# Two transformer layers with grouped-query attention and feed-forward blocks

A Trainium2 kernel in raw Bass, and a series of changes to it. Each change is traced through the code, then its result is given.

`program_order` builds one list, `order`, of steps for the start, for 32 attention units (two layers, four batches, four head groups) and for the end, and every engine's block walks this list and issues its own part of each step. In a unit the PE computes transposed scores (`st`), the Scalar engine takes their exponential into `probs`, GpSimd masks it in layer 1, the PE multiplies by `v_sb` into PSUM bank 6 (`pv`), and the Vector engine transposes and normalizes (`norm`). Projection, feed-forward and weight-split work fills the remaining time, with weights and activations split into a high and a low part for three-term matmuls. `nc.sync` stores the q and k projections to DRAM scratch and loads them back into `q_sb`, a ring of three units, and `k_sb`. Counting semaphores such as `st_filled`, `exp_done`, `pv_done`, `staged` and `q_loaded` order the engines against each other.

## The inputs

The reference program's inputs, by name, type and shape:

~~~text
L0_attn_x: float32 [4, 256, 512]
L0_attn_Wq: float32 [512, 512]
L0_attn_Wk: float32 [128, 512]
L0_attn_Wv: float32 [128, 512]
L0_attn_Wo: float32 [512, 512]
L0_ffn_W1: float32 [512, 2048]
L0_ffn_fc1_bias: float32 [2048]
L0_ffn_W2: float32 [2048, 512]
L0_ffn_fc2_bias: float32 [512]
L1_attn_w_qkv: float32 [768, 512]
L1_attn_b_qkv: float32 [768]
L1_attn_w_dense: float32 [512, 512]
L1_attn_b_dense: float32 [512]
L1_ffn_w12: float32 [1024, 512]
L1_ffn_b12: float32 [1024]
L1_ffn_w3: float32 [512, 512]
L1_ffn_b3: float32 [512]
~~~

## The kernel

This version passes the check below. Parts that the changes do not touch are left out, as marked.

~~~python
from contextlib import ExitStack
import numpy as np
import concourse.bass as bass
from concourse import mybir
F32 = mybir.dt.float32
F32R = mybir.dt.float32r
BF16 = mybir.dt.bfloat16
I32 = mybir.dt.int32
ALU = mybir.AluOpType
ACT = mybir.ActivationFunctionType
AX = mybir.AxisListType
P = 128
B, T, D = 4, 256, 512
HD = 16
NH, NKV = 32, 8
REP = NH // NKV
KT = D // P
QKV = (NH + 2 * NKV) * HD
S = 4
UH = NH // S
TT = T // P
NT = B * TT
LU = B * S
UNITS = 2 * LU
ROWS = 96
MROW = 96
EPS = 1e-5
SCALES = (1.0 / 4.0, 1.0 / 16.0)
MASKED = -1e38
GUESS = 0x5F3759DF
CHUNKS = (2048 // P, 512 // P)
PIECE = 512
RAW = 4
MT_SLOT = 5
RING = 3
ST_BANKS = (0, 1)
WORK_BANKS = (2, 3, 4, 5, 7)
PV_BANK = 6
HID = 4
HT = 4
COST = {"up": 681, "down": 681, "wo": 693, "qkv": 363, "xn": 440, "v": 220, "st": 233, "m": 235, "mt": 110, "pv": 995}
def halves(x):
    return {"up": 4, "down": 2, "wo": 4, "qkv": 8}.get(x[0], 1)
def parts(x):
    return [("part", x, p) for p in range(halves(x) - 1)] + [x]
def slot_of(n):
    return n % RING
def half_tiles(L, h):
    ns = sorted((B * L + 2 * h, B * L + 2 * h + 1), key=slot_of)
    return [TT * (n % B) + t for n in ns for t in range(TT)]
def cost(x):
    return COST.get((x[1] if x[0] == "part" else x)[0], 0)
def spread(slots, fill, weights):
    total = sum(map(cost, fill)) + sum(cost(x) for slot in slots for x in slot)
    done, k, upto = 0.0, 0, 0.0
    for slot, w in zip(slots, weights):
        upto += total * w / sum(weights)
        done += sum(map(cost, slot))
        while k < len(fill) and (cost(fill[k]) == 0 or done + cost(fill[k]) / 2 <= upto):
            slot.append(fill[k])
            done += cost(fill[k])
            k += 1
    slots[-1] += fill[k:]
    return slots
def followers(x):
    if x[0] == "xn":
        return [(1, ("drain", x))]
    if x[0] == "qkv" and direct(x):
        return [(1, ("drain", x)), (1, ("store",) + x[1:])]
    if x[0] == "qkv":
        return [(1, ("drain", x)), (2, ("turn", x)), (4, ("round", x)), (4, ("store",) + x[1:])]
    if x[0] == "up" and x[1] == 0 and x[2] % 2 == 1:
        c = x[2]
        if c == 1:
            return [(0, ("hidden", 0, 0)), (0, ("hidden", 0, 1)), (10, ("hidden_lo", 0, 0)), (11, ("hidden_lo", 0, 1))]
        return [(0, ("hidden", 0, c - 1)), (0, ("hidden", 0, c)), (1, ("hidden_lo", 0, c - 1)), (2, ("hidden_lo", 0, c))]
    if x[0] == "up" and x[1] == 1:
        c = x[2]
        if x[3] == 0:
# ... lines 80 to 86 left out
def with_followers(slots):
    due = [[] for _ in range(len(slots) + 5)]
    o = []
    for g, slot in enumerate(slots):
        head = [k for k, x in enumerate(slot) if x[0] in ("st", "m", "mt", "mrow")]
        cut = head[-1] + 1 if head else 0
        for x in slot[:cut] + due[g] + slot[cut:]:
# ... lines 94 to 97 left out
                else:
                    due[g + d].append(y)
    for left in due[len(slots):]:
        o += left
    return o
def split(L, what, *ks):
    return [("split", L, what, k) for k in ks]
def start_slots():
    o = [[("stats", 0, 0), ("root", 0, 0), ("rstd", 0, 0), ("ln", 0)] + split(0, "attn", 4, 5)]
    o += [[("xn", 0, 0), ("xn", 0, 1)] + split(0, "attn", 0, 1)]
    o += [[("stats", 0, 1), ("root", 0, 1), ("rstd", 0, 1), ("ln", 1)]]
    o += [parts(("qkv", 0, 2)) + split(0, "attn", 2, 3)]
    o += [parts(("qkv", 0, 0))]
    o += [[("xn", 1, 0), ("xn", 1, 1)] + split(0, "up", 0, 1)]
    o += [parts(("qkv", 0, 1)) + [("v", 0)]]
    o += [parts(("up", 0, 0, 0)) + [("fill", 0)], parts(("up", 0, 1, 0))]
    ms = spread([[("m", 0, i)] for i in range(8)], parts(("qkv", 1, 2)), [1] * 8)
    later = parts(("qkv", 1, 0))
    ms += spread([[("m", 1, i)] for i in range(4)], later, [1] * 4)
    ms[1].append(("fill", 1))
    ms[4].append(("fill", 2))
    ms[7].append(("mrow", 0))
    ms[8] += [("mt", 0), ("load_q", 2)]
    ms[9] += split(0, "up", 2, 3)
    ms[10] += split(0, "down", 0, 1)
    return o + ms
def unit_slots(u):
    L, v = divmod(u, LU)
    n, s = divmod(u, S)
    b = n - B * L
    slots = [[("st", u, i)] for i in range(8)]
    for i in range(8):
        if i < 4 and u + 1 < UNITS:
            slots[i].append(("m", u + 1, i + 4))
        if i >= 4 and u + 2 < UNITS:
            slots[i].append(("m", u + 2, i - 4))
        if i == MT_SLOT and u + 1 < UNITS:
            slots[i] += [("mt", u + 1), ("mrow", u + 1)]
    if s == 2 and n + 1 < 2 * B:
        slots[0].insert(0, ("load_k", n + 1, 0))
    if s == 0 and n > 0:
        slots[0].insert(0, ("load_k", n, 1))
    if 0 < u < UNITS - 2:
        slots[0].insert(0, ("load_q", u + 2))
    if u > 0:
        slots[1].append(("pv", u - 1, 1))
        slots[2].append(("norm", u - 1, 0))
        slots[3] += [("norm", u - 1, 1), ("norm", u - 1, 2)]
        slots[4].append(("norm", u - 1, 3))
        slots[5].append(("ctx", u - 1))
    slots[5].append(("pv", u, 0))
    if s == 0 and n > 0:
        slots[2].append(("v", n))
    fill = []
    if u < LU - 1:
        p = u + 1
        fill += parts(("up", 0, 2 * p, 0)) + parts(("up", 0, 2 * p + 1, 0))
    else:
        c, j = divmod(u - (LU - 1), 2)
        if c < 2 * CHUNKS[1]:
            fill += parts(("up", 1, c, j))
    if u < 2:
        slots[2].append(("load_x", 2 + u))
    if u in (1, 3):
        c = 2 + u // 2
        slots[2].append(("stats", 0, c, 0))
        slots[3].append(("stats", 0, c, 1))
        for j in range(3):
            slots[4 + j].append(("newton", 0, c, j))
    if u == 1:
        slots[5].append(("load_bias",))
    if u == 2:
        slots[6].append(("bias",))
    if s == 0 and B <= n + 2 < 2 * B:
        c = n + 2 - B
        slots[2].append(("stats", 1, c, 0))
        slots[4].append(("stats", 1, c, 1))
        for j in range(3):
            slots[5 + j].append(("newton", 1, c, j))
    if s == 3 and n + 2 < 2 * B:
        for c in ((0, 1, 2) if n == 0 else (n + 2,)):
            slots[2 if n else 2 * c].append(("plus", c // B, TT * (c % B)))
            slots[4 if n else 2 * c + 1].append(("plus", c // B, TT * (c % B) + 1))
    if s == 2 and n + 2 < 2 * B:
        slots[2].append(("ln", n + 2))
        slots[4].append(("xn", n + 2, 0))
        slots[5].append(("xn", n + 2, 1))
    if u < LU:
        fill += [x for t in range(HT) for x in parts(("down", 0, u, t))]
    else:
        q, t = divmod(v - 3, 4)
        if 0 <= q < CHUNKS[1] - 1:
            fill += parts(("down", 1, q, t))
        if u == UNITS - 1:
            for t, i in enumerate((2, 3, 5, 6)):
                slots[i] += parts(("down", 1, q, t))
    if s == 3 and n + 2 < 2 * B:
        k = 4 if u == LU - 1 else len(fill)
        fill[k:k] = parts(("qkv", n + 2, 2))
    if s == 0 and 0 < n < 2 * B - 1:
        fill += parts(("qkv", n + 1, 0))
    if s == 2 and n + 1 < 2 * B:
        fill += parts(("qkv", n + 1, 1))
    if s == 1 and n > 0:
        k = 8 if u < LU else 0
        fill = fill[:k] + parts(("wo", n - 1, 0)) + parts(("wo", n - 1, 1)) + fill[k:]
    if u < LU - 2:
        slots[4] += split(0, "up", 2 * u + 4, 2 * u + 5)
    if 0 < u < LU:
        slots[1] += split(0, "down", 2 * u, 2 * u + 1)
    if u < S:
        slots[7] += split(0, "attn", 6 + u)
    if LU - 6 <= u < LU - 3:
        k = (2, 0, 1)[u - (LU - 6)]
        slots[7] += split(1, "attn", 2 * k, 2 * k + 1)
    if u in (LU + 1, LU + 2):
        k = 6 + 2 * (u - LU - 1)
        slots[3] += split(1, "attn", k)
        slots[7] += split(1, "attn", k + 1)
    if u == LU - 2:
        slots[5] += split(1, "up", 0, 1)
    if u >= LU and v < CHUNKS[1] * 4 - 2:
        slots[5] += split(1, "up", v + 2)
    if u >= LU and v % 4 == 2:
        slots[6] += split(1, "down", 2 * (v // 4), 2 * (v // 4) + 1)
    return spread(slots, fill, WEIGHTS[L])
WEIGHTS = ((1, 1, 1, 1.3, 1.3, 1, 1, 1), (1, 1, 1, 1.3, 1.3, 1, 1, 1))
def end_slots():
    u, n = UNITS - 1, 2 * B - 1
    a, b = parts(("wo", n, 0)), parts(("wo", n, 1))
    return [[("pv", u, 1), ("norm", u, 0), ("norm", u, 1), ("norm", u, 2), ("norm", u, 3), ("ctx", u)] + a[:3] + b[:3], a[3:] + b[3:]]
def program_order():
    slots = start_slots()
    for u in range(UNITS):
        slots += unit_slots(u)
    o = with_followers(slots + end_slots())
    for tile in range(NT):
        k = max(k for k, x in enumerate(o) if adds_to(x) == (1, tile))
        rows = [j for j, x in enumerate(o) if j > k and x[0] == "mrow"]
        o.insert((rows[0] if rows else k) + 1, ("out", tile))
    return o
def adds_to(x):
    if x[0] == "wo":
        return x[1] // B, TT * (x[1] % B) + x[2]
    if x[0] == "plus":
        return x[1], x[2]
    if x[0] == "add":
        L, p, t = x[1:]
        return L, half_tiles(L, 2 * p // CHUNKS[L])[t]
    return None
# ... lines 248 to 265 left out
def direct(x):
    return x[0] == "qkv" and x[1] < B
def emptied_by(step):
    if step[0] in ("m", "mt", "v", "wo") or step[0] == "qkv" and not direct(step):
        return step
    if step[0] == "drain" and (step[1][0] == "xn" or direct(step[1])):
        return step[1]
    if step[0] == "add":
        return ("down",) + step[1:]
    if step[0] == "gate":
        return "up", 1, step[1], 0
    if step[0] == "hidden":
        return ("up",) + step[1:] + (step[1],)
    return None
def low_on_dve(x):
    return x[1] == 1 or x[2] != "up" or x[3] >= 24
def numbered(order, *kinds):
    return {x: k for k, x in enumerate(x for x in order if x[0] in kinds)}
def build(nc, x_in, attn_w, up_w, down_w, up_b, qkv_b, out_b, rope, out):
# ... lines 285 to 313 left out
    qscr = nc.dram_tensor("q_parts", (2 * B, S, 2 * HD, UH * T), F32, kind="Internal").ap()
    kscr = nc.dram_tensor("k_parts", (2 * B, 4, HD, NKV * T), F32, kind="Internal").ap()
    with ExitStack() as ctx:
        def sb(name, shape, dt=F32):
            return ctx.enter_context(nc.sbuf_tensor(name, shape, dt))
        def sem(name):
            return ctx.enter_context(nc.semaphore(name))
        banks = ctx.enter_context(nc.psum_tensor("banks", [P, 8, 512], F32))
        x_res = sb("x_res", [P, NT, D])
        w_qkv = sb("w_qkv", [P, 2, 3, KT, 2 * P], F32R)
        w_out = sb("w_out", [P, 2, S, D], F32R)
        raw = sb("raw", [P, RAW, PIECE])
        w_up = sb("w_up", [P, 2, 2, PIECE], F32R)
        w_down = sb("w_down", [P, 2, 2, PIECE], F32R)
        hid = sb("hid", [P, HID, 2, 512], F32R)
        hid_f = sb("hid_f", [P, 2, 512])
        xn = sb("xn", [P, TT, D])
        xnT = sb("xnT", [P, RING, 2, KT, T], F32R)
        q_sb = sb("q_sb", [P, RING, UH, T], F32R)
        k_sb = sb("k_sb", [P, NKV, T], F32R)
        v_t = sb("v_t", [P, 2, T])
        v_sb = sb("v_sb", [P, TT, NKV, 2 * HD])
        stage = sb("stage", [P, 2, 2, 2, T], F32R)
        probs = sb("probs", [P, 8, 512])
        neg_max = sb("neg_max", [P, S, UH, TT])
        max_t = sb("max_t", [TT * UH, 2, P], F32R)
        o_tok = sb("o_tok", [P, 2 * T])
        o_rec = sb("o_rec", [P, 16])
        o_div = sb("o_div", [P, T])
        o_t = sb("o_t", [P, T])
        ctxT = sb("ctxT", [P, 2, S, T], F32R)
        qkv_v = sb("qkv_v", [P, 2, T])
        rot_a = sb("rot_a", [P, 2, T])
        rot_b = sb("rot_b", [P, 2, T])
        table = sb("table", [P, 2, T])
        bias_qkv = sb("bias_qkv", [P, QKV // P])
        bias_up = sb("bias_up", [P, 24])
        bias_out = sb("bias_out", [P, 2, D])
        ident = sb("ident", [P, P])
# ... lines 353 to 407 left out
        out_done = sem("out_done")
        def st_index(u, i):
            return 8 * u + i
        def unit(u):
            n, s = divmod(u, S)
            return n, s, s // 2
        def wait_stored(eng, k):
            eng.wait_ge(staged[k % 2], 32 * (k // 2))
        def wait_stage_free(eng, k):
            if k == 2:
                eng.wait_ge(first_k, 64)
            elif k == 3:
                for j in range(2):
                    eng.wait_ge(first_q[j], 64)
            elif k > 3:
                wait_stored(eng, k - 2)
        def wait_fill_read(eng, x):
            if x[0] == "qkv" and not direct(x):
                eng.wait_ge(wk_copied, cp[x] + 1)
            elif x[0] == "up" and x[1] == 1 and x[3] == 0:
                eng.wait_ge(gate_done, x[2] + 1)
            elif x[0] == "up":
                eng.wait_ge(full_done, hids["hidden", x[1], x[2]] + 1)
            else:
                eng.wait_ge(wk_emptied, em[x] + 1)
        def wait_low_part(eng, x):
            if x in lo_dve:
                eng.wait_ge(lo_split_dve, lo_dve[x] + 1)
            else:
                eng.wait_ge(lo_split_pool, lo_pool[x] + 1)
        def wait_tile_sum(eng, x):
            if x[0] == "plus":
                eng.wait_ge(plus_done, pls[x] + 1)
            else:
                eng.wait_ge(wk_emptied, em[x if x[0] == "wo" else ("down",) + x[1:]] + 1)
        def wait_pair_used(eng, c_pair):
            eng.wait_ge(wk_filled, wk[("down",) + c_pair + (HT - 1,)] + 1)
        def chunk_at(k):
            return (0, k) if k < 2 * CHUNKS[0] else (1, k - 2 * CHUNKS[0])
        def stat_tiles(x):
            return range(TT * x[2], TT * x[2] + TT)
        def piece(L, what, k):
            if what == "attn":
                if k < 6:
                    to = [w_qkv[:, h, k // 2, 2 * (k % 2):2 * (k % 2) + 2, :].rearrange("p k n -> p (k n)") for h in range(2)]
                else:
                    to = [w_out[:, h, k - 6, :] for h in range(2)]
                return attn_w[L][:, k * PIECE:(k + 1) * PIECE], to
            if what == "up":
                c, j = (k, 0) if L == 0 else divmod(k, 2)
                slot = k % 2
                return up_w[L][c % CHUNKS[L]][:, j * PIECE:(j + 1) * PIECE], [w_up[:, slot, h, :] for h in range(2)]
            return down_w[L][k % CHUNKS[L]], [w_down[:, k % 2, h, :] for h in range(2)]
# ... lines 461 to 473 left out
        IDENT, K_ZERO, ONES_V, ALL_MADE, EARLY = 3, 4, 5, 8, 6
        block = ctx.enter_context(nc.Block())
        @block.sync
        def _(sp_):
            def load_x(b):
                sp_.dma_start(x_res[:, TT * b:TT * b + TT, :],
                              x_in[b].rearrange("(t p) d -> p t d", p=P)).then_inc(x_loaded[b], 16)
# ... lines 481 to 486 left out
            for x in order:
# ... lines 488 to 490 left out
                if x[0] == "store":
# ... lines 492 to 514 left out
                    else:
                        for j in range(2):
                            dst = kscr[n].rearrange("(h e) d (g t) -> e (d g) h t", e=2, g=NKV)[j]
                            sp_.dma_start(dst, stage[:, k % 2, :, 0, :].bitcast(F32)).then_inc(staged[k % 2], 16)
                if x[0] == "load_q":
                    u = x[1]
                    n, s, f = unit(u)
                    k = stg[("store", n, f)]
                    wait_stored(sp_, k)
                    if u >= RING:
                        sp_.wait_ge(st_filled, st_index(u - RING, 7) + 1)
                    for e in range(2):
                        sp_.dma_start(q_sb[32 * e:32 * e + 32, u % RING, :, :].rearrange("p g t -> p (g t)").bitcast(F32),
                                      qscr[n, s]).then_inc(q_loaded[u % RING], 16)
                if x[0] == "load_k":
                    _, n, f = x
                    k = stg[("store", n, 2)]
                    wait_stored(sp_, k)
                    if n:
                        sp_.wait_ge(st_filled, st_index(S * (n - 1) + 2 * f + 1, 7) + 1)
                    g = slice(4 * f * T, (4 * f + 4) * T)
                    sp_.dma_start(k_sb[0:4 * HD, 4 * f:4 * f + 4, :].rearrange("p g t -> p (g t)").bitcast(F32),
                                  kscr[n].rearrange("q d x -> (q d) x")[:, g]).then_inc(k_loaded[f], 16)
                if x[0] == "mrow":
                    u = x[1]
                    sp_.wait_ge(wk_emptied, em[("mt", u)] + 1)
                    if u >= RING:
                        sp_.wait_ge(st_filled, st_index(u - RING, 7) + 1)
                    sp_.dma_start(q_sb[MROW:MROW + 1, u % RING, :, :].rearrange("o h t -> o (h t)").bitcast(F32),
                                  max_t[:, u % 2, :].bitcast(F32)).then_inc(m_loaded[u % RING], 16)
                if x[0] == "load_x":
                    load_x(x[1])
                if x[0] == "out":
                    tile = x[1]
                    wait_tile_sum(sp_, final[1, tile])
                    sp_.dma_start(out[tile // TT, (tile % TT) * P:(tile % TT) * P + P, :],
                                  x_res[:, tile, :]).then_inc(out_done, 16)
            sp_.wait_ge(out_done, 16 * NT)
        @block.gpsimd
        def _(pool):
            pieces = [x for x in order if x[0] == "split"]
            def load(k):
                if k >= RAW:
                    wait_low_part(pool, pieces[k - RAW])
                src, _ = piece(*pieces[k][1:])
                pool.dma_start(raw[:, k % RAW, :], src).then_inc(raw_loaded[k % RAW], 16)
            nc.gpsimd.memset(zero[:, :], 0.0).then_inc(made, 1)
# ... lines 562 to 565 left out
            pool.wait_ge(made, 2)
            nc.gpsimd.affine_select(out=ident[:, :], in_=ident[:, :], compare_op=ALU.not_equal, fill=1.0,
                                    base=0, pattern=[[-1, P]], channel_multiplier=1).then_inc(made, 1)
            pool.wait_ge(made, IDENT)
# ... lines 570 to 581 left out
            pool.wait_ge(made, ALL_MADE - 1)
            nc.gpsimd.affine_select(out=mask_qk[:, P:], in_=mask_qk[:, P:], compare_op=ALU.is_ge, fill=MASKED,
                                    base=0, pattern=[[-1, P]], channel_multiplier=1).then_inc(made, 1)
            pool.wait_ge(made, ALL_MADE)
            done = [(made, ALL_MADE)]
            def in_order():
                pool.wait_ge(*done[0])
            for x in order:
# ... lines 590 to 592 left out
                    if x in lo_pool:
                        _, to = piece(*x[1:])
                        pool.wait_ge(hi_split, k + 1)
                        in_order()
                        nc.gpsimd.tensor_tensor(to[1], raw[:, k % RAW, :], to[0].bitcast(F32),
                                                ALU.subtract).then_inc(lo_split_pool, 1)
                        done[0] = (lo_split_pool, lo_pool[x] + 1)
                    if k == EARLY + 1:
                        pool.wait_ge(first_q[0], 64)
                        for j in range(RAW):
                            load(EARLY + 2 + j)
                    elif EARLY + 2 <= k and k + RAW < len(pieces) or k in (EARLY - RAW, EARLY - RAW + 1):
                        load(k + RAW)
                if x[0] == "st" and x[1] >= LU:
                    _, u, i = x
                    tri = probs[:, i, 0:512 if i < 4 else 2 * P].rearrange("p (r t) -> p r t", r=2)[:, :, 0:P]
                    pool.wait_ge(exp_done, st_index(u, i) + 1)
                    in_order()
                    nc.gpsimd.affine_select(out=tri, in_=tri, compare_op=ALU.is_ge, fill=0.0, base=0,
                                            pattern=[[0, 2], [1, P]], channel_multiplier=-1).then_inc(mask_done, 1)
                    done[0] = (mask_done, st_index(u - LU, i) + 1)
                if x[0] == "bias":
                    pool.wait_ge(bias_loaded, 48)
                    in_order()
                    nc.gpsimd.tensor_tensor(bias_out[:, 1, :], bias_out[:, 1, :], bias_more, ALU.add).then_inc(bias_summed, 1)
                    done[0] = (bias_summed, 1)
                if x[0] == "plus":
                    _, L, tile = x
                    n, t = B * L + tile // TT, tile % TT
                    pool.wait_ge(ln_done, TT * n + t + 1)
                    if add_before[x]:
# ... lines 624 to 658 left out
        def _(pe):
            def work(x):
                if before[x]:
                    wait_fill_read(pe, before[x])
                return bank_of[x]
            def three(out_ap, lhs, rhs, first, stop, **kw):
                for j, (a, b_) in enumerate(((0, 0), (1, 0), (0, 1))):
                    mm = nc.tensor.matmul(out_ap, lhs(a), rhs(b_), start=first and j == 0, stop=stop and j == 2, **kw)
                return mm
            pe.wait_ge(made, IDENT)
            for step in order:
# ... lines 670 to 673 left out
                def mine(groups):
                    w = len(groups) // count
                    return groups[part * w:part * w + w]
# ... lines 677 to 683 left out
                if x[0] == "qkv":
                    _, n, pair = x
                    k = work(x) if opens else bank_of[x]
                    if opens:
                        pe.wait_ge(wk_emptied, em[("xn", n, 1)] + 1)
                        wait_low_part(pe, ("split", n // B, "attn", 2 * pair + 1))
                    for j, c in mine([(j, c) for j in range(2) for c in range(KT)]):
# ... lines 691 to 725 left out
                if x[0] == "mt":
# ... lines 727 to 729 left out
                    pe.wait_ge(wk_emptied, em[("m", u, 7)] + 1)
                    nc.tensor.transpose(banks[0:TT * UH, k, 0:P], neg_max[:, s, :, :].rearrange("p h t -> p (h t)"),
                                        ident[:, :]).then_inc(wk_filled, 1)
                if x[0] == "st":
                    _, u, i = x
                    n, s, f = unit(u)
                    t, g = divmod(i, 4)
                    k = st_index(u, i)
                    bank_k = ST_BANKS[k % 2]
                    if k >= 2:
                        pe.wait_ge(exp_done, k - 1)
# ... lines 741 to 744 left out
                    keys = k_sb[0:MROW + 1, 4 * f + g, t * P:t * P + P]
                    bank = banks[:, bank_k, :].rearrange("p (r t) -> p r t", r=2)
                    if n < B or t == 0:
                        mm = nc.tensor.matmul(bank, keys, q_sb[0:MROW + 1, u % RING, 2 * g:2 * g + 2, :], start=True, stop=True)
                    else:
                        later = banks[:, bank_k, 0:2 * P].rearrange("p (r t) -> p r t", r=2)
                        mm = nc.tensor.matmul(later, keys, q_sb[0:MROW + 1, u % RING, 2 * g:2 * g + 2, P:], start=True, stop=True)
                    mm.then_inc(st_filled, 1)
                if x[0] == "pv":
                    _, u, t = x
                    n, s, f = unit(u)
                    if n < B:
                        pe.wait_ge(exp_done, st_index(u, 4 * t + 3) + 1)
                    else:
                        pe.wait_ge(mask_done, st_index(u - LU, 4 * t + 3) + 1)
                    if t == 0 and u:
                        pe.wait_ge(o_turned, u)
                    if t == 0 and s == 0:
                        pe.wait_ge(wk_emptied, em[("v", n)] + 1)
                    for g in range(4):
                        o = banks[32 * g:32 * g + 32, PV_BANK, :]
                        p_ = probs[:, 4 * t + g, :]
                        if n >= B and t == 1:
                            o = o.rearrange("p (r t) -> p r t", r=2)[:, :, P:2 * P]
                            p_ = p_[:, 0:2 * P].rearrange("p (r t) -> p r t", r=2)
                        mm = nc.tensor.matmul(o, v_sb[:, t, 4 * f + g, :], p_, start=t == 0, stop=t == 1,
                                              skip_group_check=True)
                    mm.then_inc(pv_done, 1)
                if x[0] == "wo":
                    _, n, t = x
                    k = work(x) if opens else bank_of[x]
                    pe.wait_ge(ctx_lo, S * n + part + 1)
                    if opens:
                        wait_low_part(pe, ("split", n // B, "attn", 9))
                    for s in mine(range(S)):
                        mm = three(banks[:, k, :], lambda h: ctxT[:, h, s, t * P:t * P + P],
                                   lambda h: w_out[:, h, s, :], s == 0, s == S - 1)
                    if closes:
                        mm.then_inc(wk_filled, 1)
                if x[0] == "up":
                    _, L, c, j = x
                    n0, n1 = sorted((B * L + 2 * (c // CHUNKS[L]), B * L + 2 * (c // CHUNKS[L]) + 1), key=slot_of)
# ... lines 787 to 789 left out
                    if opens:
                        wait_low_part(pe, ("split", L, "up", c if L == 0 else 2 * c + j))
                        for n in (n0, n1):
                            pe.wait_ge(wk_emptied, em[("xn", n, 1)] + 1)
                    for q in mine(range(KT)):
                        mm = three(banks[:, k, :].rearrange("p (n t) -> p n t", n=2),
                                   lambda e: w_up[:, slot, e, q * P:q * P + P],
                                   lambda e: xnT[:, a:b_ + 1:b_ - a, e, q, :], q == 0, q == KT - 1)
# ... lines 798 to 813 left out
        def _(act):
            for x in order:
                if x[0] == "split":
                    k = sp[x]
                    _, to = piece(*x[1:])
                    act.wait_ge(raw_loaded[k % RAW], 16 * (k // RAW + 1))
                    wait_weights_free(act, *x[1:])
                    nc.scalar.copy(to[0], raw[:, k % RAW, :]).then_inc(hi_split, 1)
                if x[0] == "fill":
                    act.wait_ge(made, 1)
                    nc.scalar.copy(q_sb[64:ROWS, x[1], :, :].rearrange("p g t -> p (g t)"),
                                   zero[64:ROWS, :].to_broadcast([ROWS - 64, UH * T])).then_inc(q_zeroed, 1)
                if x[0] == "root":
                    k = stt[("stats",) + x[1:]]
                    tiles = stat_tiles(x)
                    t = slice(tiles[0], tiles[-1] + 1)
                    act.wait_ge(var_ready, k + 1)
                    nc.scalar.activation(dev[:, t], var_e[:, t], ACT.Sqrt).then_inc(dev_ready, 1)
                if x[0] == "xn":
                    _, n, t = x
                    act.wait_ge(wk_filled, wk[x] + 1)
                    if n >= RING and t == 0:
                        m = n - RING
                        act.wait_ge(wk_filled, max(wk[("qkv", m, j)] for j in range(3)) + 1)
                        act.wait_ge(up_done, ups[up_last[m // B, m % B // 2]] + 1)
                    nc.scalar.copy(xnT[:, slot_of(n), 0, :, t * P:t * P + P],
                                   banks[:, bank_of[x], :].rearrange("p (k t) -> p k t", k=KT)).then_inc(wk_copied, 1)
                if x[0] == "qkv":
                    _, n, pair = x
                    k = stg[("store", n, pair)]
                    w = 2 if pair < 2 else 1
                    bank = banks[:, bank_of[x], :].rearrange("p (j t) -> p j t", j=2)
                    act.wait_ge(wk_filled, wk[x] + 1)
                    if n < B:
                        wait_stage_free(act, k)
                        ins = nc.scalar.copy(stage[:, k % 2, 0, 0:w, :], bank[:, 0:w, :])
                    else:
                        act.wait_ge(c_loaded, 48)
                        if hips[x]:
                            act.wait_ge(rot_cos, hips[x])
                            act.wait_ge(rot_done, hips[x])
                        for j in range(w):
                            ins = nc.scalar.activation(qkv_v[:, j, :], bank[:, j, :], ACT.Identity,
                                                       bias=bias_qkv[:, 2 * pair + j:2 * pair + j + 1])
                    if pair == 2:
                        if n > 1:
                            act.wait_ge(wk_filled, wk[("v", n - 2)] + 1)
                        if n < B:
                            ins = nc.scalar.copy(v_t[:, n % 2, :], bank[:, 1, :])
                        else:
                            ins = nc.scalar.activation(v_t[:, n % 2, :], bank[:, 1, :], ACT.Identity, bias=bias_qkv[:, 5:6])
                    ins.then_inc(wk_copied, 1)
                if x[0] == "round":
                    x = x[1]
                    _, n, pair = x
                    k = stg[("store", n, pair)]
                    w = 2 if pair < 2 else 1
                    act.wait_ge(rot_done, hips[x] + 1)
                    wait_stage_free(act, k)
                    nc.scalar.copy(stage[:, k % 2, 0, 0:w, :], rot_b[:, 0:w, :]).then_inc(rot_hi, 1)
                if x[0] == "st":
                    _, u, i = x
                    n, s, f = unit(u)
                    t = i // 4
                    k = st_index(u, i)
                    act.wait_ge(st_filled, k + 1)
                    if u:
                        act.wait_ge(pv_done, 2 * (u - 1) + t + 1)
                    w = 2 * P if n >= B and t == 1 else 512
                    nc.scalar.activation(probs[:, i, 0:w], banks[:, ST_BANKS[k % 2], 0:w], ACT.Exp,
                                         scale=SCALES[n // B]).then_inc(exp_done, 1)
                if x[0] == "ctx":
                    u = x[1]
                    n, s, f = unit(u)
                    act.wait_ge(o_back, u + 1)
                    if n and s == 0:
                        act.wait_ge(wk_filled, wk[("wo", n - 1, 1)] + 1)
                    nc.scalar.copy(ctxT[:, 0, s, :], o_t[:, :]).then_inc(ctx_hi, 1)
                if x[0] == "hidden" and x[1] == 0:
                    c = x[2]
                    bank = banks[:, bank_of["up", 0, c, 0], :]
                    act.wait_ge(up_done, ups["up", 0, c, 0] + 1)
                    act.wait_ge(c_loaded, 48)
                    if c >= HID:
                        wait_pair_used(act, (0, (c - HID) // 2))
                    if c >= 2:
                        act.wait_ge(lo_done, c - 1)
                    bias = bias_up[:, c % CHUNKS[0]:c % CHUNKS[0] + 1]
                    nc.scalar.activation(hid[:, c % HID, 0, :], bank, ACT.Gelu_apprx_tanh, bias=bias).then_inc(hi_done, 1)
                    nc.scalar.activation(hid_f[:, c % 2, :], bank, ACT.Gelu_apprx_tanh, bias=bias).then_inc(full_done, 1)
                if x[0] == "gate":
                    c = x[1]
                    k = 2 * CHUNKS[0] + c
                    act.wait_ge(up_done, ups["up", 1, c, 0] + 1)
                    if c:
                        act.wait_ge(full_done, k)
                    else:
                        act.wait_ge(lo_done, k - 1)
                    cc = 16 + c % CHUNKS[1]
                    nc.scalar.activation(hid_f[:, 0, :], banks[:, bank_of["up", 1, c, 0], :], ACT.Silu,
                                         bias=bias_up[:, cc:cc + 1]).then_inc(gate_done, 1)
                if x[0] == "hidden_hi":
                    _, L, c = x
                    k = hids[("hidden", L, c)]
                    act.wait_ge(full_done, k + 1)
                    m_, c_ = chunk_at(k - HID)
                    wait_pair_used(act, (m_, c_ // 2))
                    nc.scalar.copy(hid[:, c % HID, 0, :], hid_f[:, 1, :]).then_inc(hi_done, 1)
        @block.vector
        def _(dve):
            steps = [0]
            def link(ins):
                steps[0] += 1
                ins.then_inc(stat_steps, 1)
                dve.wait_ge(stat_steps, steps[0])
            for x in order:
# ... lines 930 to 936 left out
                if x[0] == "stats":
                    L = x[1]
# ... lines 939 to 977 left out
                if x[0] == "ln":
                    n = x[1]
                    for t in range(TT):
                        tile = TT * (n % B) + t
                        if n:
                            dve.wait_ge(wk_filled, wk[("xn", n - 1, t)] + 1)
                        nc.vector.tensor_scalar(xn[:, t, :], x_res[:, tile, :], mv[:, tile, 0:1], rstd[:, tile:tile + 1],
                                                ALU.subtract, ALU.mult).then_inc(ln_done, 1)
# ... lines 986 to 1021 left out
                if x[0] == "v":
# ... lines 1023 to 1026 left out
                    if n:
                        dve.wait_ge(pv_done, 2 * S * n)
                    nc.vector.tensor_copy(v_sb[:, :, :, 0:HD],
                                          banks[:, bank_of[x], 0:TT * P].rearrange("p (t g d) -> p t g d", t=TT, g=NKV)
                                          ).then_inc(wk_emptied, 1)
                if x[0] == "m":
# ... lines 1033 to 1036 left out
                    if n:
                        dve.wait_ge(wk_filled, wk[("mt", u - S)] + 1)
                    w = T if n < B or t == 1 else P
                    if n >= B:
# ... lines 1041 to 1052 left out
                if x[0] == "mt":
# ... lines 1054 to 1057 left out
                    nc.vector.tensor_scalar(max_t[:, u % 2, :], banks[0:TT * UH, bank_of[x], 0:P],
                                            1.0 if u < LU else -1.0, None, ALU.mult).then_inc(wk_emptied, 1)
                if x[0] == "norm":
                    _, u, k = x
                    if k == 0:
                        dve.wait_ge(pv_done, 2 * u + 2)
                        if u:
                            dve.wait_ge(o_divided, u)
                        nc.vector.transpose(o_tok[:, :], banks[:, PV_BANK, :]).then_inc(o_turned, 1)
                    by = o_tok[:, :].rearrange("p (r q c) -> p r q c", r=2, q=8)
                    if k == 1:
# ... lines 1069 to 1090 left out
                if x[0] == "hidden" and x[1] == 1:
                    _, L, c = x
                    k = hids[x]
                    dve.wait_ge(gate_done, c + 1)
                    dve.wait_ge(up_done, ups[("up", 1, c, 1)] + 1)
                    if c:
                        dve.wait_ge(hi_done, k)
# ... lines 1098 to 1111 left out
_PERM_HEAD = [[4 * (4 * (s // 2) + g) + 2 * (s % 2) + r for g in range(4) for r in range(2)] for s in range(S)]
def _layouts(i):
    def q_rows(head_row):
        return np.array([head_row(_PERM_HEAD[s][h]) + d for s in range(S) for d in range(HD) for h in range(UH)])
    def kd(base):
        return np.array([base(g) + d for d in range(HD) for g in range(NKV)])
    def gd(base):
        return np.array([base(g) + d for g in range(NKV) for d in range(HD)])
    def by_part(w):
        return w.T.reshape(KT, P, -1).transpose(1, 0, 2)
# ... lines 1122 to 1146 left out
def kernel(**inputs):
    import concourse.bacc as _bacc
    from concourse.bass_utils import run_bass_kernel_spmd as _run
    nc = _bacc.Bacc("TRN2", target_bir_lowering=False, num_devices=1, dynamic_dma_scratch_size=4096)
    arrays = _layouts({k: np.asarray(v) for k, v in inputs.items()})
    a = {k: nc.dram_tensor(f"in_{k}", v.shape, F32, kind="ExternalInput").ap() for k, v in arrays.items()}
    out = nc.dram_tensor("out", (B, T, D), F32, kind="ExternalOutput").ap()
    build(nc, a["x"], [a["attn0"], a["attn1"]], [a["up0"], a["up1"]], [a["down0"], a["down1"]],
          a["up_b"], a["qkv_b"], a["out_b"], a["rope"], out)
    r = _run(nc, [{f"in_{k}": v for k, v in arrays.items()}], core_ids=[0])
    return r.results[0]["out"]
~~~

## The check

Each version is built for the chip and then run in the instruction-level simulator with its race detector on. The run must end, and the outputs must be finite and agree with the reference within bounds. A version can fail by a data race (a PSUM bank conflict among them), a semaphore race, a deadlock, NaN or inf, wrong values, a read of memory that it has not written, or a refusal by the build. The simulator fills memory that was never written with NaN and refuses most reads of bytes that still belong to an earlier tile.

## Change 1, to the kernel above

This one passes the check and is taken as given; some later changes start from it.

~~~diff
--- before.py
+++ after.py
@@ -31,6 +31,7 @@
 CHUNKS = (2048 // P, 512 // P)
 PIECE = 512
 RAW = 4
+PROBS = 10
 MT_SLOT = 5
 RING = 3
 ST_BANKS = (0, 1)
@@ -110,14 +111,14 @@
     o += [parts(("qkv", 0, 0))]
     o += [[("xn", 1, 0), ("xn", 1, 1)] + split(0, "up", 0, 1)]
     o += [parts(("qkv", 0, 1)) + [("v", 0)]]
-    o += [parts(("up", 0, 0, 0)) + [("fill", 0)], parts(("up", 0, 1, 0))]
+    o += [parts(("up", 0, 0, 0)) + [("load_q", 2), ("fill", 0)], parts(("up", 0, 1, 0))]
     ms = spread([[("m", 0, i)] for i in range(8)], parts(("qkv", 1, 2)), [1] * 8)
     later = parts(("qkv", 1, 0))
     ms += spread([[("m", 1, i)] for i in range(4)], later, [1] * 4)
     ms[1].append(("fill", 1))
     ms[4].append(("fill", 2))
     ms[7].append(("mrow", 0))
-    ms[8] += [("mt", 0), ("load_q", 2)]
+    ms[8] += [("mt", 0), ("load_bias",)]
     ms[9] += split(0, "up", 2, 3)
     ms[10] += split(0, "down", 0, 1)
     return o + ms
@@ -140,12 +141,13 @@
     if 0 < u < UNITS - 2:
         slots[0].insert(0, ("load_q", u + 2))
     if u > 0:
-        slots[1].append(("pv", u - 1, 1))
+        slots[1] += [("pv", u - 1, t) for t in range(0 if u <= LU else 1, 2)]
         slots[2].append(("norm", u - 1, 0))
         slots[3] += [("norm", u - 1, 1), ("norm", u - 1, 2)]
         slots[4].append(("norm", u - 1, 3))
         slots[5].append(("ctx", u - 1))
-    slots[5].append(("pv", u, 0))
+    if u >= LU:
+        slots[5].append(("pv", u, 0))
     if s == 0 and n > 0:
         slots[2].append(("v", n))
     fill = []
@@ -180,8 +182,8 @@
             slots[4 if n else 2 * c + 1].append(("plus", c // B, TT * (c % B) + 1))
     if s == 2 and n + 2 < 2 * B:
         slots[2].append(("ln", n + 2))
-        slots[4].append(("xn", n + 2, 0))
-        slots[5].append(("xn", n + 2, 1))
+        slots[5 if L == 0 else 4].append(("xn", n + 2, 0))
+        slots[6 if L == 0 else 5].append(("xn", n + 2, 1))
     if u < LU:
         fill += [x for t in range(HT) for x in parts(("down", 0, u, t))]
     else:
@@ -334,7 +336,7 @@
         v_t = sb("v_t", [P, 2, T])
         v_sb = sb("v_sb", [P, TT, NKV, 2 * HD])
         stage = sb("stage", [P, 2, 2, 2, T], F32R)
-        probs = sb("probs", [P, 8, 512])
+        probs = sb("probs", [P, PROBS, 512])
         neg_max = sb("neg_max", [P, S, UH, TT])
         max_t = sb("max_t", [TT * UH, 2, P], F32R)
         o_tok = sb("o_tok", [P, 2 * T])
@@ -542,8 +544,9 @@
                         sp_.wait_ge(st_filled, st_index(u - RING, 7) + 1)
                     sp_.dma_start(q_sb[MROW:MROW + 1, u % RING, :, :].rearrange("o h t -> o (h t)").bitcast(F32),
                                   max_t[:, u % 2, :].bitcast(F32)).then_inc(m_loaded[u % RING], 16)
-                if x[0] == "load_x":
-                    load_x(x[1])
+                    if u == 0:
+                        load_x(2)
+                        load_x(3)
                 if x[0] == "out":
                     tile = x[1]
                     wait_tile_sum(sp_, final[1, tile])
@@ -605,7 +608,7 @@
                         load(k + RAW)
                 if x[0] == "st" and x[1] >= LU:
                     _, u, i = x
-                    tri = probs[:, i, 0:512 if i < 4 else 2 * P].rearrange("p (r t) -> p r t", r=2)[:, :, 0:P]
+                    tri = probs[:, st_index(u, i) % PROBS, 0:512 if i < 4 else 2 * P].rearrange("p (r t) -> p r t", r=2)[:, :, 0:P]
                     pool.wait_ge(exp_done, st_index(u, i) + 1)
                     in_order()
                     nc.gpsimd.affine_select(out=tri, in_=tri, compare_op=ALU.is_ge, fill=0.0, base=0,
@@ -763,7 +766,7 @@
                         pe.wait_ge(wk_emptied, em[("v", n)] + 1)
                     for g in range(4):
                         o = banks[32 * g:32 * g + 32, PV_BANK, :]
-                        p_ = probs[:, 4 * t + g, :]
+                        p_ = probs[:, st_index(u, 4 * t + g) % PROBS, :]
                         if n >= B and t == 1:
                             o = o.rearrange("p (r t) -> p r t", r=2)[:, :, P:2 * P]
                             p_ = p_[:, 0:2 * P].rearrange("p (r t) -> p r t", r=2)
@@ -877,10 +880,10 @@
                     t = i // 4
                     k = st_index(u, i)
                     act.wait_ge(st_filled, k + 1)
-                    if u:
-                        act.wait_ge(pv_done, 2 * (u - 1) + t + 1)
+                    if k >= PROBS:
+                        act.wait_ge(pv_done, (k - PROBS) // 4 + 1)
                     w = 2 * P if n >= B and t == 1 else 512
-                    nc.scalar.activation(probs[:, i, 0:w], banks[:, ST_BANKS[k % 2], 0:w], ACT.Exp,
+                    nc.scalar.activation(probs[:, k % PROBS, 0:w], banks[:, ST_BANKS[k % 2], 0:w], ACT.Exp,
                                          scale=SCALES[n // B]).then_inc(exp_done, 1)
                 if x[0] == "ctx":
                     u = x[1]
~~~

## Change 2, to the kernel above

~~~diff
--- before.py
+++ after.py
@@ -134,11 +134,11 @@
         if i == MT_SLOT and u + 1 < UNITS:
             slots[i] += [("mt", u + 1), ("mrow", u + 1)]
     if s == 2 and n + 1 < 2 * B:
-        slots[0].insert(0, ("load_k", n + 1, 0))
+        slots[0].append(("load_k", n + 1, 0))
     if s == 0 and n > 0:
-        slots[0].insert(0, ("load_k", n, 1))
+        slots[0].append(("load_k", n, 1))
     if 0 < u < UNITS - 2:
-        slots[0].insert(0, ("load_q", u + 2))
+        slots[0].append(("load_q", u + 2))
     if u > 0:
         slots[1].append(("pv", u - 1, 1))
         slots[2].append(("norm", u - 1, 0))
~~~

The change places the `load_k` and `load_q` steps of a unit behind the `st` and `m` of its slot 0 list instead of at the front. Two things are to be checked: whether everything now ahead of these loads on `nc.sync` can complete without their data, and whether their `st_filled` and `staged` waits still refer only to steps that come earlier in `order`.

`with_followers` emits `slot[:cut] + due[g] + slot[cut:]`, with `cut` just behind the last `st`, `m`, `mt` or `mrow`. Slot 0 now runs `st`, `m`, `due[g]`, loads. Of the kinds newly ahead, `nc.sync` issues `store`, a follower of a `qkv` one or four slots back. The loads' data are needed later: `load_q` fills `q_sb` for unit u + 2, both `load_k` halves are first needed for unit u + 2, and the first step of that unit, `("m", u + 2, 0)`, stands in slot 4 of unit u. Everything ahead stands in slot 0 of unit u or earlier, so it completes without these bytes.

The `st_filled` counts are `st_index(u - 1, 7) + 1` = 8u for `load_q`, and likewise 8u for `load_k` at u = 4n + 2 and at u = 4n. All are increments of unit u - 1 or before. For `staged`, `("qkv", n + 1, 0)` runs in unit 4n (for n = 0, in the start) and its store falls due by slot 3 of unit 4n + 1, while its load stands in unit 4n + 2. `("qkv", n + 1, 1)` runs in unit 4n + 2 and is loaded in unit 4n + 4. `("qkv", n + 2, 2)` runs in unit 4n + 3 and is loaded from unit 4n + 6. Every wait therefore points backward in `order`.

Verdict: it passes the check.

Result: the version passed the check.

## Change 3, on top of change 1

~~~diff
--- before.py
+++ after.py
@@ -146,8 +146,7 @@
         slots[3] += [("norm", u - 1, 1), ("norm", u - 1, 2)]
         slots[4].append(("norm", u - 1, 3))
         slots[5].append(("ctx", u - 1))
-    if u >= LU:
-        slots[5].append(("pv", u, 0))
+    slots[5].append(("pv", u, 0))
     if s == 0 and n > 0:
         slots[2].append(("v", n))
     fill = []
@@ -158,18 +157,17 @@
         c, j = divmod(u - (LU - 1), 2)
         if c < 2 * CHUNKS[1]:
             fill += parts(("up", 1, c, j))
-    if u < 2:
-        slots[2].append(("load_x", 2 + u))
-    if u in (1, 3):
-        c = 2 + u // 2
-        slots[2].append(("stats", 0, c, 0))
-        slots[3].append(("stats", 0, c, 1))
+    if u == 0:
+        slots[5].append(("bias",))
+        slots[2].append(("stats", 0, 2, 0))
+        slots[3].append(("stats", 0, 2, 1))
         for j in range(3):
-            slots[4 + j].append(("newton", 0, c, j))
+            slots[4 + j].append(("newton", 0, 2, j))
     if u == 1:
-        slots[5].append(("load_bias",))
-    if u == 2:
-        slots[6].append(("bias",))
+        slots[2].append(("stats", 0, 3, 0))
+        slots[3].append(("stats", 0, 3, 1))
+        for j in range(3):
+            slots[4 + j].append(("newton", 0, 3, j))
     if s == 0 and B <= n + 2 < 2 * B:
         c = n + 2 - B
         slots[2].append(("stats", 1, c, 0))
~~~

The change appends `("pv", u, 0)` to slot 5 of every unit, drops the `load_x` and unit 1 `load_bias` steps, and moves `bias` and layer 0 `stats` and `newton` earlier. Two things are to be checked: whether `bias` and `stats` find their data loaded at their new places, and whether `pv_done` advances exactly once per unit and half, as its waiters count it.

`nc.sync` issues `load_x(2)` and `load_x(3)` at the `mrow` of unit 0, in `ms[7]`, and a `("load_bias",)` step stands in `ms[8]`. The moved `stats` are in units 0 and 1, and `bias` is in slot 5 of unit 0 behind `pool.wait_ge(bias_loaded, 48)`. Both uses follow their transfers in `order`.

The version it starts from already emits `("pv", u - 1, 0)` in slot 1 through `range(0 if u <= LU else 1, 2)`, with `LU` = 16. With slot 5 now unconditional, `("pv", u, 0)` of units 0 to 15 occurs twice, and each runs `mm.then_inc(pv_done, 1)`: three increments per unit, 16 too many.

In units 1 to 30 the Vector engine empties the bank of `("m", u + 1, 6)`, which the PE fills behind the `pv` of slot 1, ahead of the `norm` in slot 2; unit 31 has no `m`. Its `norm`, for unit 30, waits for `pv_done` at 2 * 30 + 2 = 62. Units 0 to 15 give 48 and units 16 to 22 give 14, so 62 is reached after `("pv", 22, 1)`. `("pv", 30, 1)` is increment 78. Its PE side waits for `mask_done`; the `o_turned` wait is for `t == 0`. `nc.vector.transpose(o_tok[:, :], banks[:, PV_BANK, :])` thus reads bank 6 unordered against that half's matmuls, a PSUM bank conflict.

Verdict: it fails with a data race.

Result: the version failed with a data race.

~~~text
PsumBankConflict: PSUM bank conflict (core 0): PE WRITE(banks) and the earlier DVE READ(banks) both use PSUM bank 6, partitions 0-31, and nothing orders them: the earlier instruction is DVE instruction #1219 and engine PE is only synchronized with DVE instructions through #1214. Two engines may not access one 2048-byte PSUM bank within the same 32-partition quadrant at the same time, reads included and whether or not their bytes overlap (here partitions 0-127 on DVE and 0-31 on PE): the bank is one single-ported RAM per partition and the hardware does not arbitrate. On trn2 the NEFF runs to completion and NRT reports TRAINIUM_NC_ERROR_TYPE_PSUM_COLLISION (NRT_EXEC_COMPLETED_WITH_ERR, code 1004), a colliding read can return corrupted data and a colliding Activation or DVE write is mostly dropped; measured for every pairing of a PE write, an Activation read or write and a DVE read or write in one block, clean across quadrants and across banks. Order the two with a semaphore wait, or put them on different banks. (neuron-cc's scheduler fences such pairs, in a pass concourse does not run; Tile serializes the accesses to each PSUM bank.)
[cut]
~~~

## Change 4, on top of change 1

~~~diff
--- before.py
+++ after.py
@@ -158,18 +158,17 @@
         c, j = divmod(u - (LU - 1), 2)
         if c < 2 * CHUNKS[1]:
             fill += parts(("up", 1, c, j))
-    if u < 2:
-        slots[2].append(("load_x", 2 + u))
-    if u in (1, 3):
-        c = 2 + u // 2
-        slots[2].append(("stats", 0, c, 0))
-        slots[3].append(("stats", 0, c, 1))
+    if u == 0:
+        slots[5].append(("bias",))
+        slots[2].append(("stats", 0, 2, 0))
+        slots[3].append(("stats", 0, 2, 1))
         for j in range(3):
-            slots[4 + j].append(("newton", 0, c, j))
+            slots[4 + j].append(("newton", 0, 2, j))
     if u == 1:
-        slots[5].append(("load_bias",))
-    if u == 2:
-        slots[6].append(("bias",))
+        slots[2].append(("stats", 0, 3, 0))
+        slots[3].append(("stats", 0, 3, 1))
+        for j in range(3):
+            slots[4 + j].append(("newton", 0, 3, j))
     if s == 0 and B <= n + 2 < 2 * B:
         c = n + 2 - B
         slots[2].append(("stats", 1, c, 0))
@@ -608,7 +607,7 @@
                         load(k + RAW)
                 if x[0] == "st" and x[1] >= LU:
                     _, u, i = x
-                    tri = probs[:, st_index(u, i) % PROBS, 0:512 if i < 4 else 2 * P].rearrange("p (r t) -> p r t", r=2)[:, :, 0:P]
+                    tri = probs[:, i, 0:512 if i < 4 else 2 * P].rearrange("p (r t) -> p r t", r=2)[:, :, 0:P]
                     pool.wait_ge(exp_done, st_index(u, i) + 1)
                     in_order()
                     nc.gpsimd.affine_select(out=tri, in_=tri, compare_op=ALU.is_ge, fill=0.0, base=0,
~~~

The change drops the `load_x` steps and unit 1 `load_bias`, moves `bias` and layer 0 `stats` and `newton` earlier, and indexes `tri` by `i`. Two things are to be checked: whether `affine_select` works on the `probs` slot that the exp wrote and `pv` reads, and whether `x_loaded` and `bias_loaded` are satisfied by transfers issued before the moved steps need them.

The exp writes `probs[:, k % PROBS, 0:w]` and `pv` reads `probs[:, st_index(u, 4 * t + g) % PROBS, :]`, a ring of ten slots, whereas `tri` is now `probs[:, i, ...]`. The first masked unit is 16, where `st_index(16, 0)` = 128. The exp writes slot 8, and `affine_select` rewrites slot 0.

Slot 0 holds index 120, unit 15's first tile, which `("pv", 15, 0)` reads. That step stands in slot 1 of unit 16, behind `("st", 16, 0)`. GpSimd waits for `exp_done` at 129. That exp waited for `st_filled` at 129, issued on the PE ahead of `("pv", 15, 0)`, and for `pv_done` at (128 - 10) // 4 + 1 = 30, which ends with `("pv", 14, 1)`. Neither covers the read, so GpSimd's write to slot 0 races with it. Slot 8 also stays unmasked, a wrong value that would surface only in unit 16's own `pv`, later.

The loads hold: `load_x(2)` and `load_x(3)` are issued at unit 0's `mrow` in `ms[7]` and `load_bias` stands in `ms[8]`, all ahead of the moved steps, and `bias` keeps `pool.wait_ge(bias_loaded, 48)`.

Verdict: it fails with a data race.

Result: the version failed with a data race.

~~~text
RaceCondition: Single-core race (core 0)
WRITE(probs) without proper synchronization with prior op READ(probs) which is PE instruction #1847, but this WRITE is only synchronized with PE instructions through #1838.
Prior Instruction I-4063 :  PE Matmult wait:S[o_turned]>=15 out=[dt.float32@banks_set+3072:[[4096, 32], [1, 512]]] in=[dt.float32@probs_set:[[5120, 128], [1, 512]], dt.float32@v_sb_set+128:[[512, 128], [1, 32]]] start_tensor_calc=True stop_tensor_calc=False tile_size=(128, 32) tile_position=(0, 0) 
Current Instruction I-801 :  PL TensorScalarAffineSelect wait:S[ctx_lo]>=15 out=[dt.float32@probs_set:[[5120, 128], [256, 2], [1, 128]]] in=[R[Pool_zero], dt.float32@probs_set:[[5120, 128], [256, 2], [1, 128]]] base=0 pattern=[[0, 2], [1, 128]] channel_multiplier=-1 compare_op=AluOpType.is_ge fill_value=nan  update:S[mask_done]++1
~~~

## Change 5, on top of change 1

~~~diff
--- before.py
+++ after.py
@@ -158,18 +158,17 @@
         c, j = divmod(u - (LU - 1), 2)
         if c < 2 * CHUNKS[1]:
             fill += parts(("up", 1, c, j))
-    if u < 2:
-        slots[2].append(("load_x", 2 + u))
-    if u in (1, 3):
-        c = 2 + u // 2
-        slots[2].append(("stats", 0, c, 0))
-        slots[3].append(("stats", 0, c, 1))
+    if u == 0:
+        slots[5].append(("bias",))
+        slots[2].append(("stats", 0, 2, 0))
+        slots[3].append(("stats", 0, 2, 1))
         for j in range(3):
-            slots[4 + j].append(("newton", 0, c, j))
+            slots[4 + j].append(("newton", 0, 2, j))
     if u == 1:
-        slots[5].append(("load_bias",))
-    if u == 2:
-        slots[6].append(("bias",))
+        slots[2].append(("stats", 0, 3, 0))
+        slots[3].append(("stats", 0, 3, 1))
+        for j in range(3):
+            slots[4 + j].append(("newton", 0, 3, j))
     if s == 0 and B <= n + 2 < 2 * B:
         c = n + 2 - B
         slots[2].append(("stats", 1, c, 0))
@@ -766,7 +765,7 @@
                         pe.wait_ge(wk_emptied, em[("v", n)] + 1)
                     for g in range(4):
                         o = banks[32 * g:32 * g + 32, PV_BANK, :]
-                        p_ = probs[:, st_index(u, 4 * t + g) % PROBS, :]
+                        p_ = probs[:, 4 * t + g, :]
                         if n >= B and t == 1:
                             o = o.rearrange("p (r t) -> p r t", r=2)[:, :, P:2 * P]
                             p_ = p_[:, 0:2 * P].rearrange("p (r t) -> p r t", r=2)
@@ -880,10 +879,10 @@
                     t = i // 4
                     k = st_index(u, i)
                     act.wait_ge(st_filled, k + 1)
-                    if k >= PROBS:
-                        act.wait_ge(pv_done, (k - PROBS) // 4 + 1)
+                    if u:
+                        act.wait_ge(pv_done, 2 * (u - 1) + t + 1)
                     w = 2 * P if n >= B and t == 1 else 512
-                    nc.scalar.activation(probs[:, k % PROBS, 0:w], banks[:, ST_BANKS[k % 2], 0:w], ACT.Exp,
+                    nc.scalar.activation(probs[:, i, 0:w], banks[:, ST_BANKS[k % 2], 0:w], ACT.Exp,
                                          scale=SCALES[n // B]).then_inc(exp_done, 1)
                 if x[0] == "ctx":
                     u = x[1]
~~~

The change moves `bias` and layer 0 `stats` and `newton` earlier, drops `load_x` and unit 1 `load_bias`, and restores per-unit `probs` indexing in exp and `pv` and the exp's per-unit `pv_done` wait. Two things are to be checked: whether the exp's `pv_done` wait can be met given where `pv` stands in `order`, and whether exp, `affine_select` and `pv` address the same `probs` slot.

For u up to 16, `("pv", u - 1, 0)` stands in slot 1 of unit u, behind `("st", u, 0)` and `("st", u, 1)`. The first exp of unit u now waits for `pv_done` at 2 * (u - 1) + 1, which is that step. The two `st` ahead of it wait for `exp_done` at 8u - 1 and 8u, and the `pv` waits for `exp_done` at 8(u - 1) + 4 and `o_turned` at u - 1. These counts all come from earlier units, so exp and `pv` close no circle.

The exp writes `probs[:, i, 0:w]` and `pv` reads `probs[:, 4 * t + g, :]`, slots 0 to 7. GpSimd's `tri` keeps `st_index(u, i) % PROBS` with `PROBS` = 10. Its first use is unit 16, tile 0: 128 % 10 = 8. `affine_select` takes `in_=tri`, so it reads slot 8, which the exp no longer reaches; the simulator holds NaN there and refuses the read.

Masking is also misplaced: tile 2 of that unit is written in slot 2 but masked in slot 130 % 10 = 0. GpSimd takes tile 0 first, so the unwritten slot is met first.

Verdict: it reads memory that it has not written, or goes out of bounds.

Result: the version read memory that it had not written, or went out of bounds.

~~~text
RuntimeError: Attempt to read data for sbuf tensor probs (id: 21) accessed memory that's uninitialized
~~~
